# A change to a kernel

A Trainium2 kernel in raw Bass. Each change is traced through the code before it is run; then its result is given, and at the end why.

## The inputs

From the reference program:

~~~python
kernel_name = 'mk_seq_postln_d1_jaxref_r4_373e85'
~~~

The reference program's inputs, by name, type and shape:

~~~text
L0_attn_x: float32 [8, 512, 256]
L0_attn_Wq: float32 [256, 256]
L0_attn_bq: float32 [256]
L0_attn_Wk: float32 [256, 256]
L0_attn_bk: float32 [256]
L0_attn_Wv: float32 [256, 256]
L0_attn_bv: float32 [256]
L0_attn_Wo: float32 [256, 256]
L0_attn_bo: float32 [256]
L0_attn_gamma: float32 [256]
L0_attn_beta: float32 [256]
L0_attn_rel_bias: float32 [16, 32, 32]
L0_ffn_W_gate: float32 [256, 8]
L0_ffn_W1: float32 [8, 256, 1024]
L0_ffn_b1: float32 [8, 1024]
L0_ffn_W2: float32 [8, 1024, 256]
L0_ffn_b2: float32 [8, 256]
~~~

## The kernel

This version passes the check below. Parts that the changes do not touch are left out, as marked.

~~~python
from contextlib import ExitStack
import concourse.bass as bass
from concourse import mybir
from concourse.alu_op_type import AluOpType as ALU
ACT = mybir.ActivationFunctionType
AX = mybir.AxisListType
F32 = mybir.dt.float32
F32R = mybir.dt.float32r
BF16 = mybir.dt.bfloat16
I32 = mybir.dt.int32
P = 128
B, N, D = 8, 512, 256
T = B * N
H, DH = 16, 16
S = 32
HH = H // 2
NT = N // P
DC = D // P
VW = 32
BANK = 512
PAIRS = HH // 2
JOBS = 5
# ... lines 23 to 28 stand in the diff
FC = FF // P
TT = T // P
MT = 256
# ... lines 32 to 42 left out
def score_jobs(first_wide):
    wide = (lambda t: N - t * P) if first_wide else (lambda t: (t + 1) * P)
    order = (0, 1, 3, 2) if first_wide else (3, 2, 0, 1)
    full, long, short, half = order
# ... lines 47 to 52 left out
KEY_JOBS = score_jobs(True)
# ... lines 54 to 56 left out
def rsqrt(nc, dve, var, y, tmp, done, base):
    nc.vector.tensor_scalar(tmp[0], var, EPS, None, ALU.add).then_inc(done, 1)
    dve.wait_ge(done, base + 1)
    nc.vector.tensor_scalar(tmp[1].bitcast(I32), tmp[0].bitcast(I32), 1, None, ALU.arith_shift_right).then_inc(done, 1)
    dve.wait_ge(done, base + 2)
    nc.vector.tensor_scalar(y.bitcast(I32), tmp[1].bitcast(I32), -1.0, float(0x5F3759DF), ALU.mult, ALU.add
                            ).then_inc(done, 1)
    for k in range(NEWTON):
        dve.wait_ge(done, base + 3 + 3 * k)
        nc.vector.scalar_tensor_tensor(tmp[1], y, -0.5, y, ALU.mult, ALU.mult).then_inc(done, 1)
        dve.wait_ge(done, base + 4 + 3 * k)
        nc.vector.tensor_tensor(tmp[2], tmp[1], tmp[0], ALU.mult).then_inc(done, 1)
        dve.wait_ge(done, base + 5 + 3 * k)
        nc.vector.scalar_tensor_tensor(y, tmp[2], 1.5, y, ALU.add, ALU.mult).then_inc(done, 1)
def attention(nc, x, mt, w, rel, scratch_qk, scratch_o):
    ctx = ExitStack()
    with ctx:
        def sb(name, shape, dt=F32):
            return ctx.enter_context(nc.sbuf_tensor(name, shape, dt))
        def pb(name, shape, dt=F32):
            return ctx.enter_context(nc.psum_tensor(name, shape, dt))
        def sem(name):
# ... lines 79 to 86 stand in the diff
        wk_s = sb("wk_s", [P, DC, D])
        wv_s = sb("wv_s", [P, DC, D])
        bq_s = sb("bq_s", [P, 2])
        bq4 = sb("bq4", [P, 2])
        bk_s = sb("bk_s", [P, 2])
        bv_s = sb("bv_s", [P, D])
        gam = sb("gam", [P, DC])
        bet = sb("bet", [P, DC])
        xt = sb("xt", [P, NT, D])
        xh = sb("xh", [P, NT, D])
        xnt = sb("xnt", [P, DC, N])
        qf = sb("qf", [P, 2, N])
        qsp = sb("qsp", [P, 2, 2, N], F32R)
        mx = sb("mx", [P, HH, NT])
        negm = sb("negm", [HH * NT, P], F32R)
        ov = sb("ov", [P, 2, N])
        st6 = sb("st6", [P, NT, 6])
        mv = sb("mv", [P, NT, 2])
        rs = sb("rs", [P, NT])
        rt = sb("rt", [P, 3, NT])
        idf = sb("idf", [P, P])
# ... lines 108 to 125 stand in the diff
        split_step, split_ready = sem("split_step"), sem("split_ready")
        scr_out = [sem(f"scr_out{i}") for i in range(2)]
        rows_in = [[sem(f"rows_in{i}{j}") for j in range(2)] for i in range(2)]
        st_ready, st_free = sem("st_ready"), sem("st_free")
        sm_ready, sm_free = sem("sm_ready"), sem("sm_free")
        max_in = sem("max_in")
# ... lines 132 to 158 stand in the diff
            def store_split(b, half):
                un = 2 * b + half
                for a in range(2):
                    sp.wait_ge(split_ready, 2 * un + a + 1)
                    sp.dma_start(scratch_qk[half, a].rearrange("t p n -> p t n"), qsp[:, a, :, :].bitcast(F32)
                                 ).then_inc(scr_out[half], 16)
# ... lines 165 to 180 stand in the diff
                sp.wait_ge(pv_free, 1 + 2 * un + q + 1)
                sp.dma_start(scratch_o[bass.ds(4 * b + 2 * half + q, 1), :, :].rearrange("a p n -> (a p) n"),
                             ov[:, q, :]).then_inc(o_out[q], 16)
            def step(b, half, more, more_x):
                un = 2 * b + half
                g = PROLOGUE_GEN + GEN * b + half * STEP_GEN[0]
                if more_x and half == 0:
                    sp.wait_ge(xh_ready, NT * (b + 2))
                    load_x(b + 2)
                if more:
                    store_split(b + 1, half)
                    sp.wait_ge(scr_out[half], 32 * (b + 2 + half)).then_inc(sp_own, 1)
                    sp.wait_ge(st_ready, UJOBS * un + UJOBS // 2)
# ... lines 194 to 197 left out
                if more:
                    sp.wait_ge(st_ready, UJOBS * (un + 1))
                    load_rows(b + 1, half, 1)
# ... lines 201 to 207 stand in the diff
            load_max(PROLOGUE_GEN - 1, 0)
            with sp.Fori(0, B - 2) as b:
                for half in range(2):
# ... lines 211 to 218 left out
        def _(pool):
            nc.gpsimd.memset(idf[:, :], 0.0).then_inc(consts, 1)
            nc.gpsimd.memset(idb[:, :], 0.0).then_inc(consts, 1)
            nc.gpsimd.memset(mask_q[:, :], 0.0).then_inc(consts, 1)
            nc.gpsimd.memset(mask_k[:, :], 0.0).then_inc(consts, 1)
            nc.gpsimd.memset(vaug[:, :, :, :, :], 0.0).then_inc(consts, 1)
            pool.wait_ge(consts, 5)
            for t in (idf, idb):
                nc.gpsimd.affine_select(out=t[:, :], in_=t[:, :], compare_op=ALU.not_equal, fill=1.0, base=0,
                                        pattern=[[-1, P]], channel_multiplier=1).then_inc(consts, 1)
            nc.gpsimd.affine_select(out=mask_q[:, :], in_=mask_q[:, :], compare_op=ALU.is_ge, fill=MASKED, base=0,
                                    pattern=[[-1, P]], channel_multiplier=1).then_inc(consts, 1)
# ... lines 231 to 240 stand in the diff
                if half:
                    pool.wait_ge(scr_out[0], 32 * (b + 1)).then_inc(own, 1)
                else:
                    pool.wait_ge(scr_out[1], 32 * (b + 1)).then_inc(own, 1)
                nc.gpsimd.tensor_copy(qsp[:, a, 0, :], qf[:, a, :]).then_inc(split_step, 1)
                pool.wait_ge(split_step, 2 * un + a + 1).then_inc(own, 1)
                nc.gpsimd.tensor_tensor(qsp[:, a, 1, :], qf[:, a, :], qsp[:, a, 0, :].bitcast(F32), ALU.subtract
                                        ).then_inc(split_ready, 1)
            def normalise(n, src):
                pool.wait_ge(ln_step, LN_STEPS * (n + 1)).then_inc(own, 1)
                for t in range(NT):
                    nc.gpsimd.tensor_scalar(xh[:, t, :], src[:, t, :], mv[:, t, 0:1], rs[:, t:t + 1],
                                            ALU.subtract, ALU.mult).then_inc(xh_ready, 1)
            normalise(0, xh)
# ... lines 255 to 258 left out
            normalise(1, xt)
            def step(b, half, more, more_x):
# ... lines 261 to 264 left out
                if more_x and half:
                    normalise(b + 2, xt)
            with pool.Fori(0, B - 2) as b:
                for half in range(2):
# ... lines 269 to 284 stand in the diff
                    nc.scalar.activation(qf[:, 0, :], pg[:, :], ACT.Identity, bias=bq4[:, half:half + 1],
                                         scale=SCALE).then_inc(gen_free, 1)
                else:
                    nc.scalar.activation(qf[:, 1, :], pg[:, :], ACT.Identity, bias=bk_s[:, half:half + 1],
                                         scale=1.0).then_inc(gen_free, 1)
            def exps(un, n):
                pair, j = divmod(n, JOBS)
                q = pair // 2
                if n % (UJOBS // 2) == 0:
                    act.wait_ge(pv_ready, 2 * un + q + 1)
                act.wait_ge(st_ready, UJOBS * un + n + 1)
                nc.scalar.activation(probs[:, q, JOBS * (pair % 2) + j, :], st[n % ST_BANKS][:, :],
# ... lines 297 to 307 left out
            def step(b, half, more):
                un = 2 * b + half
                g = PROLOGUE_GEN + GEN * b + half * STEP_GEN[0]
                for n in range(UJOBS):
# ... lines 312 to 321 left out
                    step(b, half, True)
            for half in range(2):
                step(B - 1, half, False)
# ... lines 325 to 350 stand in the diff
                base = LN_STEPS * n
                dve.wait_ge(ln_step, base + NT).then_inc(stats_seen, 1)
                for t in range(NT):
                    nc.vector.bn_aggr(mv[:, t, :], st6[:, t, :]).then_inc(ln_step, 1)
                dve.wait_ge(ln_step, base + 2 * NT)
                rsqrt(nc, dve, mv[:, :, 1], rs[:, :], [rt[:, k, :] for k in range(3)], ln_step, base + 2 * NT)
            def xnt_out(g, c):
                dve.wait_ge(gen_ready, g + c + 1)
                nc.vector.tensor_scalar(xnt[:, c, :], pg[:, :], gam[:, c:c + 1], bet[:, c:c + 1],
                                        ALU.mult, ALU.add).then_inc(gen_free, 1)
            def v_out(half, g):
                dve.wait_ge(gen_ready, g + 1)
                nc.vector.tensor_tensor(
                    vaug[:, half, :, :, 0:DH], pg[:, :].rearrange("p (t h d) -> p t h d", t=NT, h=HH),
                    bv_s[:, half * P:(half + 1) * P].rearrange("p (a h d) -> p a h d", a=1, h=HH).to_broadcast(
                        [P, NT, HH, DH]), ALU.add).then_inc(gen_free, 1)
            def maxima(un, n):
                pair, j = divmod(n, JOBS)
                job = QUERY_JOBS[j]
                dve.wait_ge(sm_ready, UJOBS * un + n + 1)
                bank = sm[n % MX_BANKS]
                if job[0][2] == job[-1][2] and len(job) == 2:
                    t = job[0][1]
                    ins = nc.vector.tensor_reduce(
                        mx[:, 2 * pair:2 * pair + 2, t], bank[:, :].rearrange("p (a m) -> p a m", a=2), AX.X, ALU.max)
                else:
                    for a, t, cols, at in job:
                        ins = nc.vector.tensor_reduce(mx[:, 2 * pair + a, t:t + 1], bank[:, at:at + cols],
                                                      AX.X, ALU.max)
                ins.then_inc(sm_free, 1)
            def neg_out(un, g):
                dve.wait_ge(gen_ready, g + 1)
# ... lines 383 to 397 stand in the diff
                maxima(0, n)
            neg_out(0, PROLOGUE_GEN - 1)
            def step(b, half, more, more_x):
                un = 2 * b + half
                g = PROLOGUE_GEN + GEN * b + half * STEP_GEN[0]
                if more or half == 0:
                    neg = g + (2 if half == 0 else 0) + 2 if more else g
                    for n in range(UJOBS):
                        if more and half == 0 and n in X_AT:
                            xnt_out(g, X_AT.index(n))
                        if more_x and half:
                            if n in STATS_AT:
                                if n == STATS_AT[0]:
                                    dve.wait_ge(x_in, 16 * (b + 1)).then_inc(stats_seen, 1)
                                statistics(STATS_AT.index(n), xt)
                            if n == DEVIATION_AT:
                                deviations(b + 2)
# ... lines 415 to 421 left out
            for half in range(2):
                step(B - 2, half, True, False)
            for half in range(2):
# ... lines 425 to 438 stand in the diff
            def transpose_x(b, g, c):
                free_gen(g + c)
                if c == 0:
                    pe.wait_ge(xh_ready, NT * (b + 1))
                for t in range(NT):
                    ins = nc.tensor.transpose(pg[:, t * P:(t + 1) * P], xh[:, t, c * P:(c + 1) * P], idf[:, :])
                ins.then_inc(gen_ready, 1)
            def project(half, wts, g):
                free_gen(g)
                for c in range(DC):
                    ins = nc.tensor.matmul(pg[:, :], wts[:, c, half * P:(half + 1) * P], xnt_at(c),
                                           start=(c == 0), stop=(c == DC - 1))
                ins.then_inc(gen_ready, 1)
            def project_v(half, g):
                free_gen(g)
                for t in range(NT):
                    for c in range(DC):
                        ins = nc.tensor.matmul(pg[:, t * P:(t + 1) * P], xnt[:, c, t * P:(t + 1) * P],
                                               wv_s[:, c, half * P:(half + 1) * P],
                                               start=(t == 0 and c == 0), stop=(c == DC - 1), skip_group_check=True)
                ins.then_inc(gen_ready, 1)
            def query_scores(un, half, n):
                pair, j = divmod(n, JOBS)
                pe.wait_ge(sm_free, UJOBS * un + n + 1)
# ... lines 463 to 470 stand in the diff
            def key_scores(un, half, n):
                pair, j = divmod(n, JOBS)
                pe.wait_ge(st_free, UJOBS * un + n + 1)
                bank = st[n % ST_BANKS]
# ... lines 475 to 484 stand in the diff
            def transpose_max(un, g):
                pe.wait_ge(sm_free, MX_BANKS + UJOBS * (un + 1))
                free_gen(g)
                nc.tensor.transpose(pg[0:HH * NT, 0:P], mx[:, :, :].rearrange("p h t -> p (h t)"), idf[:, :]
                                    ).then_inc(gen_ready, 1)
            def values(un, half, q):
                pe.wait_ge(st_free, ST_BANKS + UJOBS * un + 2 * JOBS * (q + 1))
                pe.wait_ge(pv_free, 2 * un + q + 1)
                for t in range(NT):
                    for r in range(4):
                        pr, a = divmod(r, 2)
                        j, at = [(j, c[3]) for j, job in enumerate(KEY_JOBS) for c in job if c[:2] == (a, t)][0]
                        ins = nc.tensor.matmul(po[VW * r:VW * (r + 1), t * P:N], vaug[:, half, t, 4 * q + r, :],
                                               probs[:, q, JOBS * pr + j, at:at + N - t * P],
                                               start=(t == 0), stop=(t == NT - 1), skip_group_check=True,
                                               tile_position=(0, VW * r))
                ins.then_inc(pv_ready, 1)
            for c in range(DC):
                transpose_x(0, 0, c)
            for half in range(2):
# ... lines 505 to 512 stand in the diff
            def step(b, half, more):
                un = 2 * b + half
                g = PROLOGUE_GEN + GEN * b + half * STEP_GEN[0]
# ... lines 516 to 519 left out
                for n in range(UJOBS):
                    if more and half == 0 and n in X_AT:
                        transpose_x(b + 1, g, X_AT.index(n))
                    if more and n in QK_AT:
                        a = QK_AT.index(n)
                        project(half, (wq_s, wk_s)[a], qk + a)
                    if n == PV_AT:
                        values(un, half, 0)
# ... lines 528 to 534 stand in the diff
                values(un, half, 1)
                if more:
                    project_v(half, neg + 1)
            with pe.Fori(0, B - 1) as b:
# ... lines 539 to 544 left out
def after_attention(nc, w, scratch_o, rows, acc, slots, table):
    ctx = ExitStack()
    with ctx:
        def sb(name, shape, dt=F32):
            return ctx.enter_context(nc.sbuf_tensor(name, shape, dt))
        def pb(name, shape, dt=F32):
            return ctx.enter_context(nc.psum_tensor(name, shape, dt))
        def sem(name):
            return ctx.enter_context(nc.semaphore(name))
        wo_s = sb("wo_s", [P, DC, D])
        bo_s = sb("bo_s", [P, D])
        wg_s = sb("wg_s", [P, DC, E])
# ... lines 557 to 561 left out
        ov = sb("ov2", [P, 4, N])
        xt = sb("xt2", [P, NT, D])
        xb = sb("xb2", [P, NT, D])
        rec = sb("rec", [P, NT, H])
        oh = sb("oh", [P, NT, D])
        oT = sb("oT", [P, NT, DC * P])
# ... lines 568 to 573 left out
        x1T = sb("x1T", [P, NT, DC * P])
# ... lines 575 to 578 left out
        before = sb("before", [P, NT + 1, E], BF16)
# ... lines 580 to 606 left out
        w_in, o_in, x_in = sem("w_in2"), sem("o_in"), sem("x_in2")
# ... lines 608 to 619 left out
        CONSTS = 20
        @block.sync
        def _(sp):
            sp.sem_inc(x1_out, 32)
            for dst, src in ((wo_s[:, :, :], w["wo"].rearrange("(k p) o -> p k o", p=P)),
                             (bo_s[:, :], w["bo"].partition_broadcast(P)),
                             (wg_s[:, :, :], w["wg"].rearrange("(k p) e -> p k e", p=P))):
                sp.dma_start(dst, src).then_inc(w_in, 16)
            sp.wait_ge(c_done, CONSTS)
# ... lines 629 to 632 left out
            with sp.Fori(0, B) as b:
# ... lines 634 to 637 left out
                sp.dma_start(xt[:, :, :], w["x"][bass.ds(b, 1), :, :].rearrange("a (t p) d -> p (a t) d", p=P)
                             ).then_inc(x_in, 16)
# ... lines 640 to 642 left out
        def _(pool):
# ... lines 644 to 669 left out
            pool.wait_ge(w_in, 48)
            pool.wait_ge(empty_out, 16)
            def scatter(t, r, done):
                nc.gpsimd.indirect_dma_start(out=slots, out_offset=bass.IndirectOffsetOnAxis(idx[:, t, r:r + 1], 0),
                                             in_=pay[:, t, r, :], in_offset=None, bounds_check=E * T - 1,
                                             oob_is_err=False).then_inc(done, 16)
            def x_and_bias(b):
                pool.wait_ge(x_in, 16 * (b + 1)).then_inc(own, 1)
                for t in range(NT):
                    ins = nc.gpsimd.tensor_tensor(xb[:, t, :], xt[:, t, :], bo_s[:, :], ALU.add)
# ... lines 680 to 702 left out
        def _(act):
# ... lines 704 to 708 left out
            def step(b, more):
                act.wait_ge(x1_ready, b + 1)
                for dst in (rows, acc):
                    act.dma_start(dst[bass.ds(N * b, N), :].rearrange("(t p) d -> p t d", p=P), x1[:, :, :]
# ... lines 713 to 726 left out
        def _(pe):
            pe.sem_inc(a_ready, 1)
            pe.wait_ge(c_done, CONSTS)
            pe.wait_ge(w_in, 48)
# ... lines 731 to 736 left out
            def normal_heads(b):
                pe.wait_ge(oh_ready, b + 1)
                for t in range(NT):
                    for c in range(DC):
                        ins = nc.tensor.transpose(pt[:, t // 2, (t % 2 * DC + c) * P:(t % 2 * DC + c + 1) * P],
# ... lines 742 to 744 left out
            def project_out(b, k):
                pe.wait_ge(oT_ready, 2 * b + k + 1)
                for t in (2 * k, 2 * k + 1):
                    for c in range(DC):
                        ins = nc.tensor.matmul(pc[:, k, t % 2 * D:(t % 2 + 1) * D], oT[:, t, c * P:(c + 1) * P],
                                               wo_s[:, c, :], start=(t % 2 == 0 and c == 0), stop=(c == DC - 1),
                                               skip_group_check=True)
                ins.then_inc(c_ready, 1)
            def gates(b):
                pe.wait_ge(x1_ready, b + 1)
                for t in range(NT):
                    for c in range(DC):
                        ins = nc.tensor.transpose(pt[:, t // 2, (t % 2 * DC + c) * P:(t % 2 * DC + c + 1) * P],
# ... lines 758 to 760 left out
                for t in range(NT):
                    if t % 2 == 0:
                        pe.wait_ge(x1T_ready, 2 * b + t // 2 + 1)
                    for c in range(DC):
                        ins = nc.tensor.matmul(pa[:, 0, t * E:(t + 1) * E], x1T[:, t, c * P:(c + 1) * P],
                                               wg_s[:, c, :], start=(t == 0 and c == 0), stop=(c == DC - 1),
                                               skip_group_check=True)
                ins.then_inc(g_ready, 1)
            def positions(b):
# ... lines 770 to 774 left out
                nc.tensor.matmul(pa[:, 1, NT * E:2 * NT * E], ones[:, :],
                                 picked_b[:, :, :].rearrange("p t e -> p (t e)"),
                                 start=False, stop=True, skip_group_check=True).then_inc(pos_ready, 1)
# ... lines 778 to 802 left out
        def _(dve):
            dve.wait_ge(c_done, CONSTS)
            at = [0]
# ... lines 806 to 809 left out
            def link(ins):
                ins.then_inc(d, 1)
                at[0] += 1
                dve.wait_ge(d, base[0] + at[0])
            def normalise_heads(b):
                dve.wait_ge(a_ready, b + 2)
                heads = pa[:, :, :].rearrange("p t (h e) -> p t h e", h=H)
                link(nc.vector.reciprocal(rec[:, :, :], heads[:, :, :, DH]))
                nc.vector.tensor_tensor(oh[:, :, :].rearrange("p t (h e) -> p t h e", h=H), heads[:, :, :, 0:DH],
                                        wide(rec[:, :, :].rearrange("p t (h a) -> p t h a", a=1), [P, NT, H, DH]),
                                        ALU.mult).then_inc(oh_ready, 1)
            def step(b, more):
# ... lines 822 to 836 left out
                dve.wait_ge(d, base[0] + at[0]).then_inc(own, 1)
# ... lines 838 to 845 left out
                dve.wait_ge(d, base[0] + at[0])
# ... lines 847 to 858 left out
                dve.wait_ge(d, base[0] + at[0]).then_inc(own, 1)
# ... lines 860 to 901 left out
                nc.vector.tensor_reduce(tied[0:1, 0:1], pa[0:1, 1, NT * E:2 * NT * E], AX.X, ALU.add).then_inc(pos_used, 1)
# ... lines 903 to 932 left out
def experts(nc, w, rows, acc, slots, table):
    ctx = ExitStack()
    with ctx:
        def sb(name, shape, dt=F32):
            return ctx.enter_context(nc.sbuf_tensor(name, shape, dt))
        def pb(name, shape, dt=F32):
            return ctx.enter_context(nc.psum_tensor(name, shape, dt))
        def sem(name):
            return ctx.enter_context(nc.semaphore(name))
# ... lines 942 to 968 left out
        py = [pb(f"py{i}", [P, BANK]) for i in range(MH)]
        w_in, b_in = two("w_in3"), two("b_in")
# ... lines 971 to 1004 left out
        def _(sp):
            sp.dma_start(lst[:, :, :, :].rearrange("p a s c -> p a (s c)"),
                         slots.rearrange("(a p s) c -> p a (s c)", a=2, p=P)).then_inc(lst_in, 16)
            def load_weights(e, q):
                for dst, src in ((w1_s[q], w["w1"][bass.ds(e, 1), :, :].rearrange("a (k p) f -> p (a k) f", p=P)),
                                 (w2_s[q], w["w2"][bass.ds(e, 1), :, :].rearrange("a (k p) d -> p (a k) d", p=P))):
                    sp.dma_start(dst[:, :, :], src).then_inc(w_in[q], 16)
            def load_biases(e, q):
                for dst, src in ((b1_s[q], w["b1"][bass.ds(e, 1), :, :].rearrange("a p c -> (a p) c")),
                                 (b2_s[q], w["b2"][bass.ds(e, 1), :].to_broadcast([P, D]))):
                    sp.dma_start(dst[:, :], src).then_inc(b_in[q], 16)
# ... lines 1016 to 1027 left out
        def _(pool):
# ... lines 1029 to 1050 left out
            def add(k):
                pool.wait_ge(ys_ready, k + 1).then_inc(own, 1)
                for h in range(MH):
                    nc.gpsimd.indirect_dma_start(out=acc, out_offset=bass.IndirectOffsetOnAxis(idx[2][:, h:h + 1], 0),
                                                 in_=ys[:, h, :], in_offset=None, bounds_check=T + SPARE - 1,
                                                 oob_is_err=True, compute_op=ALU.add).then_inc(added, 16)
                    pool.wait_ge(added, k * (16 * MH) + 16 * (h + 1)).then_inc(own, 1)
                pool.sem_inc(ys_free, 1)
            def body(e, q, t, k):
# ... lines 1060 to 1062 left out
                add(k)
# ... lines 1064 to 1068 left out
            add(last)
            shift(last + 1, spare[:, :])
            add(last + 1)
        @block.tensor
        def _(pe):
# ... lines 1074 to 1081 left out
            def transpose_rows(k):
                pe.wait_ge(xg_in, (k + 1) * (16 * MH))
                for h in range(MH):
                    for c in range(DC):
# ... lines 1086 to 1089 left out
            def body(e, q, t, k):
                pe.wait_ge(xT_ready, k + 1)
                for i in range(FC // 2):
                    for f in (2 * i, 2 * i + 1):
                        cols = slice(f * P, (f + 1) * P)
                        for c in range(DC):
                            for n, (lhs, rhs) in enumerate(((w1_hi, xT_hi), (w1_hi, xT_lo), (w1_lo, xT_hi))):
                                ins = nc.tensor.matmul(ph[i][:, f % 2, :], lhs[q][:, c, cols], rhs[:, c, :],
                                                       start=(f % 2 == 0 and c == 0 and n == 0),
                                                       stop=(c == DC - 1 and n == 2), skip_group_check=True)
# ... lines 1100 to 1103 left out
                for i in range(FC // 2):
                    pe.wait_ge(h_lo_ready, FC // 2 * k + i + 1)
                    for f in (2 * i, 2 * i + 1):
                        for h in range(MH):
                            cols = slice(h * P, (h + 1) * P)
                            for n, (lhs, rhs) in enumerate(((hT_hi, w2_hi), (hT_hi, w2_lo), (hT_lo, w2_hi))):
                                ins = nc.tensor.matmul(py[h][:, 0:D], lhs[:, f, cols], rhs[q][:, f, :],
# ... lines 1111 to 1118 left out
        def _(act):
# ... lines 1120 to 1123 left out
            def split_high(x, q, loads):
                act.wait_ge(w_in[q], 32 * loads).then_inc(own, 1)
                for c in range(DC):
# ... lines 1127 to 1152 left out
        def _(dve):
# ... lines 1154 to 1163 left out
            def x_lo(k):
                dve.wait_ge(xT_hi_ready, k + 1)
                nc.vector.tensor_tensor(xT_lo[:, :, :], px[:, :, :], xT_hi[:, :, :].bitcast(F32), ALU.subtract
                                        ).then_inc(xT_ready, 1)
            def split_low(x, q, loads):
                for c in range(DC):
                    dve.wait_ge(w_hi_ready, 4 * x + c + 1)
                    ins = nc.vector.tensor_tensor(w1_lo[q][:, c, :], w1_s[q][:, c, :],
                                                  w1_hi[q][:, c, :].bitcast(F32), ALU.subtract)
                ins.then_inc(w1_ready, 1)
                for c in range(2):
                    half = slice(FC // 2 * c, FC // 2 * (c + 1))
                    dve.wait_ge(w_hi_ready, 4 * x + c + 3)
                    ins = nc.vector.tensor_tensor(w2_lo[q][:, half, :], w2_s[q][:, half, :],
                                                  w2_hi[q][:, half, :].bitcast(F32), ALU.subtract)
# ... lines 1179 to 1182 left out
            def body(e, q, t, k):
                for i in range(FC // 2):
                    dve.wait_ge(h_hi_ready, FC // 2 * k + i + 1)
                    pair_of = slice(2 * i, 2 * i + 2)
                    nc.vector.tensor_tensor(hT_lo[:, pair_of, :], hT[:, pair_of, :], hT_hi[:, pair_of, :].bitcast(F32),
                                            ALU.subtract).then_inc(h_lo_ready, 1)
                x_lo(k + 1)
                for h in range(MH):
                    dve.wait_ge(y_ready, MH * k + h + 1)
                    nc.vector.tensor_tensor(yb[:, h, :], py[h][:, 0:D], b2_s[q][:, :], ALU.add
# ... lines 1193 to 1195 left out
                for h in range(MH):
                    ins = nc.vector.tensor_scalar(ys[:, h, :], yb[:, h, :],
                                                  wts_s[:, bass.ds(e * (MH * ET) + t * MH + h, 1)], None, ALU.mult)
# ... lines 1199 to 1204 left out
def last_layernorm(nc, acc, out):
    ctx = ExitStack()
    with ctx:
        def sb(name, shape, dt=F32):
            return ctx.enter_context(nc.sbuf_tensor(name, shape, dt))
        def sem(name):
            return ctx.enter_context(nc.semaphore(name))
# ... lines 1212 to 1222 left out
        def _(sp):
            sp.sem_inc(y_ready, 2)
            with sp.Fori(0, B // 2) as pair:
                for q in range(2):
                    sp.wait_ge(y_ready, 2 * pair + q + 1)
                    sp.dma_start(a[q][:, :, :], acc[bass.ds(N * (2 * pair + q), N), :].rearrange(
# ... lines 1229 to 1241 left out
        def _(dve):
            STEPS = 2 * NT + RSQRT_STEPS + NT - 1
            with dve.Fori(0, B // 2) as pair:
                for q in range(2):
# ... lines 1246 to 1256 left out
                    for t in range(NT):
                        nc.vector.tensor_scalar(y[q][:, t, :], a[q][:, t, :], mv[:, t, 0:1], rs[:, t:t + 1],
                                                ALU.subtract, ALU.mult).then_inc(y_ready if t == NT - 1 else d, 1)
def build(nc, w, out):
    scratch_qk = nc.dram_tensor("scratch_qk", (2, 2, 2, P, N), F32).ap()
    scratch_o = nc.dram_tensor("scratch_o", (4 * B, P, N), F32).ap()
# ... lines 1263 to 1265 left out
    attention(nc, w["x"], w["mt"], w, w["rel"], scratch_qk, scratch_o)
    with nc.sbuf_tensor("table", [1, 3, E], I32) as table:
        after_attention(nc, w, scratch_o, rows, acc, slots, table)
        experts(nc, w, rows, acc, slots, table)
# ... lines 1270 to 1281 stand in the diff
    import numpy as np
    import concourse.bacc as bacc
    from concourse.bass_utils import run_bass_kernel_spmd
    a = {k: np.asarray(v) for k, v in inputs.items()}
    def by_lane(wt):
        return wt.reshape(2, HH, DH, D).transpose(3, 0, 2, 1).reshape(D, D)
    arrays = {
        "x": a["L0_attn_x"], "mt": interpolation(), "rel": a["L0_attn_rel_bias"],
        "wq": by_lane(a["L0_attn_Wq"]), "wk": by_lane(a["L0_attn_Wk"]),
        "wv": a["L0_attn_Wv"].T, "wo": a["L0_attn_Wo"].T,
        "bq": a["L0_attn_bq"].reshape(2, HH, DH).transpose(2, 1, 0).reshape(P, 2),
        "bk": a["L0_attn_bk"].reshape(2, HH, DH).transpose(2, 1, 0).reshape(P, 2),
        "bv": a["L0_attn_bv"], "bo": a["L0_attn_bo"],
        "gamma": a["L0_attn_gamma"].reshape(DC, P).T, "beta": a["L0_attn_beta"].reshape(DC, P).T,
# ... lines 1296 to 1299 left out
    arrays = {k: np.ascontiguousarray(v) for k, v in arrays.items()}
    nc = bacc.Bacc("TRN2", target_bir_lowering=False, num_devices=1)
    w = {k: nc.dram_tensor("in_" + k, v.shape, mybir.dt.from_np(v.dtype), kind="ExternalInput").ap()
         for k, v in arrays.items()}
    out = nc.dram_tensor("out", (B, N, D), F32, kind="ExternalOutput").ap()
# ... lines 1305 to 1307 left out
~~~

## The check

Each version is built for the chip and then run in the instruction-level simulator with its race detector on. The run must end, and the outputs must be finite and agree with the reference within bounds. A version can fail by a data race, a semaphore race, a deadlock, NaN or inf, wrong values, a read of memory that it has not written, or a refusal by the build. The simulator fills memory that was never written with NaN and refuses most reads of bytes that still belong to an earlier tile.

## Change 1, to the kernel above

~~~diff
--- before.py
+++ after.py
@@ -23,6 +23,9 @@
 UJOBS = PAIRS * JOBS
 ST_BANKS, MX_BANKS = 4, 2
 SCALE = DH ** -0.5
+GRID_SCALE = (N - 1) ** -2
+QK_AT_ROW = 2 * S
+MAX_ROW = QK_AT_ROW + 3 * DH
 EPS = 1e-5
 MASKED = -1e30
 E, TOPK, FF = 8, 2, 4 * D
@@ -79,8 +82,7 @@
             return ctx.enter_context(nc.semaphore(name))
         qs = sb("qs", [P, 2, HH, N], F32R)
         ks = sb("ks", [P, 2, HH, N], F32R)
-        qs2 = sb("qs2", [P, 2, HH, N], F32R)
-        ks2 = sb("ks2", [P, N], F32R)
+        mt_r = sb("mt_r", [2 * S, 1, N], F32R)
         probs = sb("probs", [P, 2, 2 * JOBS, BANK])
         vaug = sb("vaug", [P, 2, NT, HH, VW])
         wq_s = sb("wq_s", [P, DC, D])
@@ -108,18 +110,17 @@
         idb = sb("idb", [P, P], BF16)
         mask_q = sb("mask_q", [P, P], BF16)
         mask_k = sb("mask_k", [P, P], BF16)
-        mtf = sb("mtf", [P, N])
+        mtf = sb("mtf", [2 * S, N])
         relr = probs[0:S, 0, 0:4, :].rearrange("p a n -> p (a n)")[:, 0:H * 2 * S].rearrange(
             "p (h a j) -> p h a j", h=H, a=2)
-        rhi = qsp[:, 0, 0, :]
         st = [pb(f"st{i}", [P, BANK]) for i in range(ST_BANKS)]
         sm = [pb(f"sm{i}", [P, BANK]) for i in range(MX_BANKS)]
         po = pb("po", [P, BANK])
         pg = pb("pg", [P, BANK])
-        w_in, x_in = sem("w_in"), sem("x_in")
+        mt_in, x0_in, w_in, x_in = sem("mt_in"), sem("x0_in"), sem("w_in"), sem("x_in")
+        mt_ready, ks_rel = sem("mt_ready"), sem("ks_rel")
         consts = sem("consts")
-        r_ready, r_used = sem("r_ready"), sem("r_used")
-        ks_const = sem("ks_const")
+        r_ready, r_high, r_low, bq_ready = sem("r_ready"), sem("r_high"), sem("r_low"), sem("bq_ready")
         ln_step, stats_seen, xh_ready = sem("ln_step"), sem("stats_seen"), sem("xh_ready")
         own, sp_own = sem("own"), sem("sp_own")
         gen_ready, gen_free = sem("gen_ready"), sem("gen_free")
@@ -132,27 +133,31 @@
         pv_ready, pv_free = sem("pv_ready"), sem("pv_free")
         o_out = [sem(f"o_out{i}") for i in range(2)]
         block = ctx.enter_context(nc.Block())
-        WEIGHTS = 15
+        CONSTS = 11
+        WEIGHTS = 9
         LN_STEPS = 2 * NT + RSQRT_STEPS
         def xnt_at(c):
             return xnt[:, c, :]
         @block.sync
         def _(sp):
             sp.sem_inc(scr_out[1], 32)
-            for dst, src in (
-                (mtf[0:S, :], mt), (mtf[64:96, :], mt), (mtf[96:128, :], mt),
-                (relr[:, :, 0, :], rel.rearrange("h i j -> i h j")),
-                (relr[:, :, 1, :], rel.rearrange("h i j -> i h j")),
-                (wq_s[:, :, :], w["wq"].rearrange("(k p) o -> p k o", p=P)),
-                (wk_s[:, :, :], w["wk"].rearrange("(k p) o -> p k o", p=P)),
-                (wv_s[:, :, :], w["wv"].rearrange("(k p) o -> p k o", p=P)),
-                (bq_s[:, :], w["bq"]), (bk_s[:, :], w["bk"]),
-                (bv_s[:, :], w["bv"].partition_broadcast(P)),
-                (gam[:, :], w["gamma"]), (bet[:, :], w["beta"]),
-                (xh[:, :, :], x[0].rearrange("(t p) d -> p t d", p=P)),
-                (xt[:, :, :], x[1].rearrange("(t p) d -> p t d", p=P)),
+            for dst, src, done in (
+                (xh[:, :, :], x[0].rearrange("(t p) d -> p t d", p=P), x0_in),
+                (mtf[0:S, :], mt, mt_in), (mtf[S:2 * S, :], mt, mt_in),
+                (relr[:, :, 0, :], rel.rearrange("h i j -> i h j"), mt_in),
+                (relr[:, :, 1, :], rel.rearrange("h i j -> i h j"), mt_in),
+                (wq_s[:, :, :], w["wq"].rearrange("(k p) o -> p k o", p=P), w_in),
+                (gam[:, :], w["gamma"], w_in), (bet[:, :], w["beta"], w_in),
+                (bq_s[:, :], w["bq"], w_in), (bk_s[:, :], w["bk"], w_in),
+                (wk_s[:, :, :], w["wk"].rearrange("(k p) o -> p k o", p=P), w_in),
+                (wv_s[:, :, :], w["wv"].rearrange("(k p) o -> p k o", p=P), w_in),
+                (bv_s[:, :], w["bv"].partition_broadcast(P), w_in),
+                (xt[:, :, :], x[1].rearrange("(t p) d -> p t d", p=P), w_in),
             ):
-                sp.dma_start(dst, src).then_inc(w_in, 16)
+                sp.dma_start(dst, src).then_inc(done, 16)
+            sp.wait_ge(mt_ready, 1)
+            sp.dma_start(ks[0:2 * S, :, :, :].bitcast(F32).rearrange("p a h n -> p (a h) n"),
+                         mt_r[:, :, :].bitcast(F32).to_broadcast([2 * S, H, N])).then_inc(ks_rel, 16)
             def load_x(b):
                 sp.dma_start(xt[:, :, :], x[bass.ds(b, 1), :, :].rearrange("a (t p) d -> p (a t) d", p=P)
                              ).then_inc(x_in, 16)
@@ -165,16 +170,14 @@
             def load_rows(b, half, part):
                 heads = slice(HH // 2 * part, HH // 2 * (part + 1))
                 q_parts = scratch_qk[half, 0].rearrange("t (i h) n -> (t i) h n", h=HH)
-                k_parts = scratch_qk[half, 1].rearrange("t (i h) n -> t i h n", h=HH)
-                for r in range(2):
-                    sp.dma_start(qs[2 * DH * r:2 * DH * (r + 1), half, heads, :].bitcast(F32), q_parts[:, heads, :]
-                                 ).then_inc(rows_in[half][part], 16)
-                for r in range(4):
-                    sp.dma_start(ks[DH * r:DH * (r + 1), half, heads, :].bitcast(F32), k_parts[r // 2, :, heads, :]
-                                 ).then_inc(rows_in[half][part], 16)
+                k_parts = scratch_qk[half, 1].rearrange("t (i h) n -> (t i) h n", h=HH)
+                at = QK_AT_ROW
+                for dst, src in ((qs[at:at + 2 * DH], q_parts), (qs[at + 2 * DH:at + 3 * DH], q_parts[0:DH]),
+                                 (ks[at:at + DH], k_parts[0:DH]), (ks[at + DH:at + 3 * DH], k_parts)):
+                    sp.dma_start(dst[:, half, heads, :].bitcast(F32), src[:, heads, :]).then_inc(rows_in[half][part], 16)
             def load_max(g, half):
                 sp.wait_ge(gen_free, g + 1)
-                sp.dma_start(qs2[0:1, half, :, :].bitcast(F32).rearrange("p h (t n) -> p (h t) n", n=P),
+                sp.dma_start(qs[MAX_ROW:MAX_ROW + 1, half, :, :].bitcast(F32).rearrange("p h (t n) -> p (h t) n", n=P),
                              negm[:, :].bitcast(F32)).then_inc(max_in, 16)
             def store_o(b, half, q):
                 un = 2 * b + half
@@ -201,7 +204,6 @@
                 store_o(b, half, 1)
             for half in range(2):
                 store_split(0, half)
-            for half in range(2):
                 sp.wait_ge(scr_out[half], 32 * (1 + half))
                 for part in range(2):
                     load_rows(0, half, part)
@@ -231,10 +233,9 @@
             nc.gpsimd.affine_select(out=mask_k[:, :], in_=mask_k[:, :], compare_op=ALU.is_ge, fill=MASKED, base=0,
                                     pattern=[[1, P]], channel_multiplier=-1).then_inc(consts, 1)
             nc.gpsimd.memset(vaug[:, :, :, :, DH:DH + 1], 1.0).then_inc(consts, 1)
-            nc.gpsimd.memset(qs2[0:64, :, :, :].bitcast(F32), 0.0).then_inc(consts, 1)
-            nc.gpsimd.memset(ks2[0:64, :].bitcast(F32), 0.0).then_inc(consts, 1)
-            pool.wait_ge(consts, 12)
-            nc.gpsimd.memset(ks2[0:1, :].bitcast(F32), 1.0).then_inc(consts, 1)
+            pool.wait_ge(consts, CONSTS - 1)
+            nc.gpsimd.memset(ks[3 * S:P, :, :, :].bitcast(F32), 1.0).then_inc(consts, 1)
+            pool.wait_ge(consts, CONSTS)
             def split(b, half, a, g):
                 un = 2 * b + half
                 pool.wait_ge(gen_free, g + 1).then_inc(own, 1)
@@ -269,16 +270,19 @@
                     step(b, half, True, True)
             for half in range(2):
                 step(B - 2, half, True, False)
-        CONSTS = 13
         @block.scalar
         def _(act):
             act.sem_inc(st_free, ST_BANKS)
             act.sem_inc(pv_free, 1)
             act.sem_inc(o_out[0], 16)
             act.sem_inc(o_out[1], 16)
+            for h in range(H):
+                act.wait_ge(r_ready, h + 1)
+                nc.scalar.mul(qs[0:2 * S, h // HH, h % HH, :], st[h % ST_BANKS][0:2 * S, :], GRID_SCALE
+                              ).then_inc(r_high, 1)
             act.wait_ge(w_in, 16 * WEIGHTS)
-            nc.scalar.mul(bq4[:, :], bq_s[:, :], SCALE).then_inc(r_used, 1)
-            act.wait_ge(r_used, 1)
+            nc.scalar.mul(bq4[:, :], bq_s[:, :], SCALE).then_inc(bq_ready, 1)
+            act.wait_ge(bq_ready, 1)
             def project_out(un, half, a, g):
                 act.wait_ge(gen_ready, g + 1)
                 if a == 0:
@@ -325,26 +329,6 @@
         @block.vector
         def _(dve):
             dve.sem_inc(sm_free, MX_BANKS)
-            dve.wait_ge(w_in, 16 * WEIGHTS)
-            nc.vector.tensor_copy(ks[64:128, 0, 0, :], mtf[64:128, :]).then_inc(ks_const, 1)
-            dve.wait_ge(ks_const, 1)
-            nc.vector.tensor_tensor(ks2[64:128, :], mtf[64:128, :], ks[64:128, 0, 0, :].bitcast(F32), ALU.subtract
-                                    ).then_inc(ks_const, 1)
-            for half in range(2):
-                for h in range(HH):
-                    if half + h:
-                        nc.vector.tensor_copy(ks[64:128, half, h, :], mtf[64:128, :]).then_inc(ks_const, 1)
-            for h in range(H):
-                dve.wait_ge(r_ready, h + 1)
-                if h:
-                    dve.wait_ge(ks_const, 1 + H + 3 * h)
-                nc.vector.tensor_copy(rhi[64:128, :], st[h % 2][64:128, :]).then_inc(ks_const, 1)
-                dve.wait_ge(ks_const, 1 + H + 3 * h + 1)
-                nc.vector.tensor_copy(qs[64:96, h // HH, h % HH, :], rhi[64:96, :].bitcast(F32)).then_inc(ks_const, 1)
-                nc.vector.tensor_tensor(qs[96:128, h // HH, h % HH, :], st[h % 2][96:128, :],
-                                        rhi[96:128, :].bitcast(F32), ALU.subtract).then_inc(ks_const, 1)
-            dve.wait_ge(ks_const, 1 + H + 3 * H)
-            nc.vector.tensor_copy(qs2[64:128, :, :, :], qs[64:128, :, :, :].bitcast(F32)).then_inc(ks_const, 1)
             def statistics(t, src):
                 nc.vector.bn_stats(st6[:, t, :], src[:, t, :]).then_inc(ln_step, 1)
             def deviations(n):
@@ -383,15 +367,24 @@
                 if not isinstance(un, int) or un:
                     dve.wait_ge(max_in, 16 * un)
                 nc.vector.tensor_scalar(negm[:, :], pg[0:HH * NT, 0:P], -1.0, None, ALU.mult).then_inc(gen_free, 1)
-            for n, src in enumerate((xh, xt)):
-                if n:
-                    dve.wait_ge(xh_ready, NT)
-                for t in range(NT):
-                    statistics(t, src)
-                deviations(n)
-                if n == 0:
-                    for c in range(DC):
-                        xnt_out(0, c)
+            dve.wait_ge(mt_in, 64)
+            nc.vector.tensor_copy(mt_r[:, 0, :], mtf[:, :]).then_inc(mt_ready, 1)
+            dve.wait_ge(x0_in, 16)
+            for t in range(NT):
+                statistics(t, xh)
+            deviations(0)
+            for h in range(H):
+                dve.wait_ge(r_high, h + 1)
+                low = qs[S:2 * S, h // HH, h % HH, :]
+                nc.vector.scalar_tensor_tensor(low, st[h % ST_BANKS][S:2 * S, :], GRID_SCALE, low.bitcast(F32),
+                                               ALU.mult, ALU.subtract).then_inc(r_low, 1)
+            dve.wait_ge(w_in, 16 * WEIGHTS)
+            for c in range(DC):
+                xnt_out(0, c)
+            for t in range(NT):
+                statistics(t, xt)
+            dve.wait_ge(xh_ready, NT)
+            deviations(1)
             for half in range(2):
                 v_out(half, 4 + 3 * half)
             for n in range(UJOBS):
@@ -425,14 +418,14 @@
                 step(B - 1, half, False, False)
         @block.tensor
         def _(pe):
+            pe.wait_ge(mt_in, 64)
+            for h in range(H):
+                if h >= ST_BANKS:
+                    pe.wait_ge(r_low, h - ST_BANKS + 1)
+                nc.tensor.matmul(st[h % ST_BANKS][0:2 * S, :], relr[:, h, :, :].rearrange("p a j -> p (a j)"),
+                                 mtf[0:S, :], start=True, stop=True).then_inc(r_ready, 1)
+            pe.wait_ge(consts, CONSTS)
             pe.wait_ge(w_in, 16 * WEIGHTS)
-            for h in range(H):
-                if h >= 2:
-                    pe.wait_ge(ks_const, 1 + H + 3 * (h - 1))
-                nc.tensor.matmul(st[h % 2][64:128, :], relr[:, h, :, :].rearrange("p a j -> p (a j)"), mtf[0:S, :],
-                                 start=True, stop=True).then_inc(r_ready, 1)
-            pe.wait_ge(consts, CONSTS)
-            pe.wait_ge(ks_const, 2 + H + 3 * H)
             def free_gen(g):
                 if not isinstance(g, int) or g:
                     pe.wait_ge(gen_free, g)
@@ -463,8 +456,8 @@
                 bank = sm[n % MX_BANKS]
                 for m, (a, t, cols, at) in enumerate(QUERY_JOBS[j]):
                     h = 2 * pair + a
-                    nc.tensor.matmul(bank[:, at:at + cols], qs[:, half, h, t * P:(t + 1) * P],
-                                     ks[:, half, h, 0:cols], start=(m == 0), stop=False, skip_group_check=True)
+                    nc.tensor.matmul(bank[:, at:at + cols], qs[0:MAX_ROW, half, h, t * P:(t + 1) * P],
+                                     ks[0:MAX_ROW, half, h, 0:cols], start=(m == 0), stop=False, skip_group_check=True)
                     ins = nc.tensor.matmul(bank[:, at + cols - P:at + cols], idb[:, :], mask_q[:, :],
                                            start=False, stop=True, skip_group_check=True)
                 ins.then_inc(sm_ready, 1)
@@ -475,10 +468,9 @@
                 for m, (a, t, cols, at) in enumerate(KEY_JOBS[j]):
                     h = 2 * pair + a
                     out = bank[:, at:at + cols]
-                    nc.tensor.matmul(out, ks[:, half, h, t * P:(t + 1) * P], qs[:, half, h, t * P:N],
+                    nc.tensor.matmul(out, ks[0:MAX_ROW + 1, half, h, t * P:(t + 1) * P],
+                                     qs[0:MAX_ROW + 1, half, h, t * P:N],
                                      start=(m == 0), stop=False, skip_group_check=True)
-                    nc.tensor.matmul(out, ks2[:, t * P:(t + 1) * P], qs2[:, half, h, t * P:N],
-                                     start=False, stop=False, skip_group_check=True)
                     ins = nc.tensor.matmul(bank[:, at:at + P], idb[:, :], mask_k[:, :],
                                            start=False, stop=True, skip_group_check=True)
                 ins.then_inc(st_ready, 1)
@@ -505,8 +497,10 @@
                 project(half, wq_s, 2 + 3 * half)
                 project(half, wk_s, 3 + 3 * half)
                 project_v(half, 4 + 3 * half)
+            pe.wait_ge(ks_rel, 16)
+            pe.wait_ge(r_low, H)
             for part in range(2):
-                pe.wait_ge(rows_in[0][part], 96)
+                pe.wait_ge(rows_in[0][part], 64)
             for n in range(UJOBS):
                 query_scores(0, 0, n)
             transpose_max(0, PROLOGUE_GEN - 1)
@@ -528,7 +522,7 @@
                     key_scores(un, half, n)
                     if ahead:
                         if n % (UJOBS // 2) == 0:
-                            pe.wait_ge(rows_in[1 - half][2 * n // UJOBS], 96 * (b + 1 + half))
+                            pe.wait_ge(rows_in[1 - half][2 * n // UJOBS], 64 * (b + 1 + half))
                         query_scores(un + 1, 1 - half, n)
                 if ahead:
                     transpose_max(un + 1, neg)
@@ -1270,12 +1264,11 @@
         last_layernorm(nc, acc, out)
 def interpolation():
     import numpy as np
-    pos = np.arange(N, dtype=np.float32) * np.float32((S - 1) / (N - 1))
-    low = np.floor(pos).astype(np.int32)
-    frac = pos - low.astype(np.float32)
+    at = np.arange(N) * (S - 1)
+    low, part = at // (N - 1), at % (N - 1)
     m = np.zeros((N, S), np.float32)
-    np.add.at(m, (np.arange(N), low), np.float32(1) - frac)
-    np.add.at(m, (np.arange(N), np.minimum(low + 1, S - 1)), frac)
+    np.add.at(m, (np.arange(N), low), N - 1 - part)
+    np.add.at(m, (np.arange(N), np.minimum(low + 1, S - 1)), part)
     m[-1] = 0
     return np.ascontiguousarray(m.T)
 def kernel(**inputs):
~~~

### Trace

1. Hunks in order.
- Constants: GRID_SCALE = 511^-2, QK_AT_ROW = 64, MAX_ROW = 64 + 48 = 112.
- SBUF: qs2 and ks2 go, mt_r [64, 1, 512] F32R arrives, mtf shrinks to 64 partitions, rhi goes.
- Semaphores: mt_in, x0_in, mt_ready, ks_rel, r_high, r_low, bq_ready replace r_used and ks_const. CONSTS = 11, WEIGHTS = 9.
- SP: loads split over three semaphores, a broadcast DMA into ks[0:64], load_rows with four DMAs, load_max into qs row 112, prologue loops merged.
- Pool: ks[96:128] memset to 1.0.
- ACT: 16 scaled copies from st into qs[0:64].
- DVE: old constant block gone; mt_r copy, residuals in qs[32:64], statistics reordered.
- PE: rel matmuls on four st banks, scores over K = 112 and K = 113, the second key matmul gone, rows_in thresholds 64.
- Host: integer interpolation weights.

2. Load counts. mt_in gets mtf twice and relr twice, so 64; both `wait_ge(mt_in, 64)` need all four. x0_in gets one, 16. w_in gets wq, gam, bet, bq, bk, wk, wv, bv, xt: nine, equal to WEIGHTS. Each wait asks for the full total, so partial increments from several DMAs cannot satisfy it.

3. Consts count. Five memsets, two identity selects, two mask selects and one vaug memset make 10 = CONSTS - 1; the ks memset makes 11. PE waits for 11. Counts agree.

4. Does the ks memset collide with loads? It covers rows 96..127, and load_rows writes ks[80:112], overlapping on 96..111. Pool does `pool.wait_ge(consts, CONSTS)` before any split; split raises split_ready; SP waits for it in store_split, then for scr_out, then loads. The memset therefore lands first, and row 112 keeps 1.0.

5. Rel pipeline, by hand. h = 0..3: PE writes st[0..3][0:64] and raises r_ready. ACT at h = 0 writes qs[0:64, 0, 0] and raises r_high; DVE waits r_high 1 and reads st[0][32:64] and qs[32:64]. PE at h = 4 waits r_low 1, so both readers of bank 0 are finished (DVE came after ACT). Middle h = 9: bank 1, r_low 6, meaning head 5 is done. Last h = 15: bank 3, r_low 12, head 11 done. Could ACT and DVE meet in a bank? ACT's next head uses another bank, and its return to the same bank needs PE's new write, which waits for r_low. The PSUM collision rule of the Trainium skill is respected.

6. Values of those rows. relr holds R twice, so rows 0..31 and 32..63 of st are identical. ACT writes the rounded high part in both. The DVE op is (st * GRID_SCALE) - low, giving the residual in place. Against ks rows 0..63 = mt twice, the sum is (high + low) * mt. Weights sum to 511 on each side, and 511^-2 cancels both. Integers up to 511 need nine bits; the Trainium skill does not state float32r's width, but dropping the mt residual loses nothing if nine bits fit, which is the only numerical premise here.

7. Operand legality. The DVE op has one PSUM tensor and one SBUF tensor, all starting at partition 32. ACT starts at 0, the memset at 96. Scores start at partition 0 with K = 112 or 113. The DMA into qs row 112 may start anywhere. No new operand steps partitions in a later dimension.

8. Row pairing. q_parts is (t i): 16 high rows then 16 low. qs 64..79 high, 80..95 low, 96..111 high. ks 64..79 high, 80..95 high, 96..111 low. Products: high·high, low·high, high·low. The missing low·low is tiny. Shapes are 32, 16, 16, 32 rows on both sides.

9. Are unwritten bytes read? Query scores use rows 0..111: 0..63 by ACT, DVE and ks_rel, the rest by load_rows; PE waits `ks_rel, 16`, `r_low, H` and rows_in 64. Key scores add row 112: ks from the memset, qs from load_max. The max_in wait on PE is in left-out lines, with its producer count of 16 per unit unchanged. Rows above 112 are never read.

10. Does load_max into qs race with query scores? Those read `qs[0:MAX_ROW...]`, which excludes row 112. Key scores are the only readers of it, as they were the only readers of qs2's row 0.

11. rows_in: four DMAs give 64 per load. Half 0 waits rows_in[1] ≥ 64(b+1), half 1 waits rows_in[0] ≥ 64(b+2); at b = 0 these are 64 and 128. Matching.

12. Merged SP loop: store_split(0,0), scr_out[0] ≥ 32, loads, then store_split(0,1). Pool's split for half 1 needs scr_out[0] ≥ 32, supplied already by the first store. No circle arises.

13. LN order. Could statistics(xt) raise ln_step before Pool's `ln_step, LN_STEPS` wait passes, or overwrite st6? xnt_out(0,0) waits gen_ready, whose transpose waits xh_ready 4, which Pool raises after that wait. deviations(0) already waited for bn_aggr, so st6 is free. mv and rs are rewritten only after `dve.wait_ge(xh_ready, NT)`.

14. Deadlock. DVE copies mt_r, does x0 statistics and its residuals, needing only loads, PE and ACT; ACT needs r_ready; PE needs r_low. SP waits only mt_ready before ks_rel. PE then waits consts, w_in, and xh_ready from Pool, which needs ln_step from before the residuals. The chain moves forward.

15. relr aliases probs: the first exps waits st_ready, raised by PE after every rel matmul. st banks reused by key scores follow r_low 16. SBUF shrinks by about 32 KiB per partition.

16. Weighing: no fault found. The riskiest access is DVE's in-place residual on qs[32:64], closed by `dve.wait_ge(r_high, h + 1)` and, for PE, `pe.wait_ge(r_low, H)`. Remaining doubt is float32r precision and left-out waits. The forecast is a pass.

Verdict before the run: it passes the check (chance of passing: 88 in 100).

### Result

The version passed the check.

## Why change 1 passed

A near version failed with a data race:

~~~text
RaceCondition: Serialization hazard (Pool instruction with Q7 core 6 writing SBUF partitions 96-111 then Pool instruction with Q7 core 0 writing SBUF partitions 96-111): the earlier instruction is Pool instruction #15 and engine Pool is only synchronized with Pool instructions through #9 when the current instruction issues; two Q7 cores both reading, or both writing, the same 16 SBUF partitions at the same time can corrupt data and hang the Pool engine (seen on trn2 hardware). Make the Pool engine wait for the earlier instruction's completion before it issues the current one.
Earlier instruction:
[cut]
~~~

From that version to this one:

~~~diff
--- before.py
+++ after.py
@@ -134,4 +134,5 @@
         o_out = [sem(f"o_out{i}") for i in range(2)]
         block = ctx.enter_context(nc.Block())
+        CONSTS = 11
         WEIGHTS = 9
         LN_STEPS = 2 * NT + RSQRT_STEPS
@@ -233,5 +234,7 @@
                                     pattern=[[1, P]], channel_multiplier=-1).then_inc(consts, 1)
             nc.gpsimd.memset(vaug[:, :, :, :, DH:DH + 1], 1.0).then_inc(consts, 1)
+            pool.wait_ge(consts, CONSTS - 1)
             nc.gpsimd.memset(ks[3 * S:P, :, :, :].bitcast(F32), 1.0).then_inc(consts, 1)
+            pool.wait_ge(consts, CONSTS)
             def split(b, half, a, g):
                 un = 2 * b + half
@@ -268,5 +271,4 @@
             for half in range(2):
                 step(B - 2, half, True, False)
-        CONSTS = 11
         @block.scalar
         def _(act):
~~~

The easiest place to break is the new `nc.gpsimd.memset(ks[3 * S:P, :, :, :].bitcast(F32), 1.0)`. Its operand starts at partition 96, so Q7 core 0 writes partitions 96-111. The Pool instructions ahead of it start at partition 0, so there core 6 writes 96-111. The bytes differ, but the message states the rule: two cores both writing the same 16 partitions at once is a hazard, and Pool must wait for the earlier completion. The GPSIMD page agrees that consecutive Pool instructions are no barrier between cores.

In the near version the last Pool wait before this memset was `pool.wait_ge(consts, 5)`, which the diff leaves untouched and which fits "synchronized ... through #9". The selects and the `vaug[:, :, :, :, DH:DH + 1]` memset were then still unordered. The message is cut before it shows the earlier instruction; #15 is likely that vaug memset.

Here `pool.wait_ge(consts, CONSTS - 1)` asks for 10: five memsets, two identity selects, two mask selects and the vaug memset. Every earlier Pool write has then completed. `pool.wait_ge(consts, CONSTS)` asks for 11, which orders the ks memset before later full-partition Pool work such as `normalise(0, xh)`. No version with only one of the two waits is shown.

On a chip. No chip run of this version is shown, and a pass in the simulator leaves that open.

The trace in hindsight. The forecast was right, but the trace did not close the risk that decided the near version. Step 3 counted 10 and 11 correctly, yet asked only whether the counts agree. Step 4 used the second wait for the overlap with the loads, and step 16 ranked the DVE residual as riskiest. The Q7 core mapping was not examined.

Step 6 is false in "Weights sum to 511 on each side": `m[-1] = 0` makes the last position's sum 0; the other 511 positions sum to 511.

Step 9 rested on a left-out `max_in` wait for PE. The pass settles, for the simulator, the doubts about float32r precision and the left-out waits.

To carry over. When a Pool instruction is added whose operand starts at another partition than its Pool neighbours, recount which Q7 core serves each 16 partitions, and check for a completion wait on both sides even when the bytes are disjoint.
